# A change to a kernel

A Trainium2 kernel in raw Bass. Each change is traced through the code before it is run; then its result is given, and at the end why.

## The inputs

From the reference program:

~~~python
kernel_name = 'mk_adaln_attn_ffn_d1_seqx_r8_0cfcb1'
~~~

The reference program's inputs, by name, type and shape:

~~~text
x: float32 [8, 128, 128]
cond_1024: float32 [8, 128]
L0_cond_Wx: float32 [128, 128]
L0_cond_Wh: float32 [128, 128]
L0_cond_b: float32 [128]
L0_attn_latent_w: float32 [128, 36]
L0_attn_latent_b: float32 [36]
L0_attn_Wd_w: float32 [16, 128, 36]
L0_attn_Wd_b: float32 [16, 36]
L0_attn_out_w: float32 [576, 128]
L0_attn_out_b: float32 [128]
L0_cond2_conv_b: float32 [128]
L0_cond2_Wp: float32 [128, 128]
L0_cond2_bp: float32 [128]
L0_cond2_Ws: float32 [128, 64]
L0_cond2_bs: float32 [64]
L0_cond2_A_log: float32 [64]
L0_cond2_dt_log: float32 [64]
L0_cond2_Wo: float32 [64, 128]
L0_cond2_bo: float32 [128]
L0_ffn_Wqkv: float32 [6, 128, 3072]
L0_ffn_q_scale: float32 [6, 64]
L0_ffn_k_scale: float32 [6, 64]
L0_ffn_Wo: float32 [6, 1024, 128]
L0_ffn_ln_g: float32 [6, 128]
L0_ffn_ln_b: float32 [6, 128]
L0_ffn_W1: float32 [6, 128, 682]
L0_ffn_b1: float32 [6, 682]
L0_ffn_W2: float32 [6, 341, 128]
L0_ffn_b2: float32 [6, 128]
~~~

## The kernel

This version passes the check below. Parts that the changes do not touch are left out, as marked.

~~~python
from contextlib import ExitStack
import concourse.bass as bass
import numpy as np
from concourse import mybir
ALU = mybir.AluOpType
ACT = mybir.ActivationFunctionType
AX_X = mybir.AxisListType.X
F32 = mybir.dt.float32
BF16 = mybir.dt.bfloat16
F32R = mybir.dt.float32r
I32 = mybir.dt.int32
P = 128
NB = 8
T = 128
D = 128
MASKED = -1e30
AH, AL = 16, 36
# ... lines 18 to 20 left out
INNER = FH * FD
FI = 341
FI_CUTS = [(0, 128), (128, 256), (256, FI)]
HALF = FD // 2
UNITS = DEPTH * NB
PV_CUTS = [(0, 6), (6, 11), (11, 16)]
BANK = 512
TANH_CLAMP = 7.99881172180175781
SMALL_SQ = float(np.float32(0.0004) * np.float32(0.0004))
TANH_N = (-2.76076847742355e-16, 2.00018790482477e-13, -8.60467152213735e-11, 5.12229709037114e-08,
          1.48572235717979e-05, 6.37261928875436e-04, 4.89352455891786e-03)
TANH_Q = (1.19825839466702e-06, 1.18534705686654e-04, 2.26843463243900e-03, 4.89352518554385e-03)
BLOCKS = (TANH_N[0:4], TANH_N[3:7], TANH_Q)
CLEAR = ((0, 0, 0), (0, 2, 5), (0, 3, 8))
UPPER = -4096
REST_BANKS_H, REST_BANK_X = (2, 3), 6
SUM_BANK_X = 4
OWN_BANKS = (5, 7)
# ... lines 39 to 44 stand in the diff
    t = np.arange(T, dtype=np.float32)
    freqs = t[:, None] * inv_freq[None, :]
    base = ((half + 0.4 * FD) / (1.4 * FD)).astype(np.float32)
    power = (t - T // 2) / np.float32(WIN // 2)
    scale = (base[None, :] ** power[:, None]).astype(np.float32)
    cos, sin = np.cos(freqs), np.sin(freqs)
    rot = [np.concatenate(a, 1) for a in (
        (cos * scale, cos * scale), (sin * scale, -sin * scale),
        (cos / scale, cos / scale), (sin / scale, -sin / scale))]
    i, j = np.arange(T)[:, None], np.arange(T)[None, :]
    causal = np.where(i >= j, 0.0, MASKED)
    window = np.where((i < j) | (i > j + WIN), MASKED, 0.0)
    shift = (j == i + 1).astype(np.float32)
    return {
        "rope": np.stack(rot, 1).astype(np.float32),
        "eye": np.eye(P, dtype=np.float32),
        "upto": (i <= j).astype(np.float32),
        "shift": shift,
# ... lines 63 to 70 left out
def program(nc, A, out):
    ctx = ExitStack()
    with ctx:
        def sb(name, shape, dt=F32):
            return ctx.enter_context(nc.sbuf_tensor(name, shape, dt))
        def sem(name):
            return ctx.enter_context(nc.semaphore(name))
        bank = ctx.enter_context(nc.psum_tensor("bank", [P, 8, BANK], F32))
        eye = sb("eye", [P, P])
# ... lines 80 to 118 left out
        X1 = sb("X1", [P, NB, D])
        X = sb("X", [P, NB, D])
        with nc.sbuf_tensor("diag_h", [P, 2, NB, D], F32R) as diag_h, nc.sbuf_tensor(
                "diag_x", [P, 2, NB, D], F32R) as diag_x:
            diag_tiles = [diag_h, diag_x]
# ... lines 124 to 194 left out
        fix_keep = own(1, NB, 3, 10)
        fix_add = in_sq[:, 84 * NB:114 * NB].rearrange("p (n a k) -> p n a k", a=3, k=10)
        fix_trace = sb("fix_trace", [P, NB, 3, 10])
        q_keep = own(1, NB, Q_TERMS)
        q_seq = sb("q_seq", [P, NB, Q_TERMS])
        q_trace = own(0, NB, Q_TERMS)
        h_own = q_trace[:, :, Q_TERMS - 1]
        h_now = sb("h_now", [P, NB])
        den_upper = sb("den_upper", [P, NB])
        den_part = own(1, NB, 2)
        quot_part = sb("quot_part", [P, NB, 2])
        clamped, rc, q0, nq, small_x = (own(0, NB) for _ in range(5))
        q_tmp = sb("q_tmp", [P, 4, NB])
        diag = [tile[:] for tile in diag_tiles]
        tri = [tile[:] for tile in (qT, kT)]
        guess_x = b1[:].rearrange("p a n -> p (a n)")[:, 0:NB * (D + 1)].rearrange("p (n k) -> p n k", k=D + 1)
        x_part = [tile[:].rearrange("p b c -> p (b c)").rearrange("p (t n) -> p t n", n=NB) for tile in (X, X1)]
        w_tmp = qk[:, 0:2, 0:D]
# ... lines 213 to 218 stand in the diff
        in_gate = sem("in_gate")
        in_const = sem("in_const")
        in_w = sem("in_w")
        stored = sem("stored")
        pool_up = sem("pool_up")
        ones_ready = sem("ones_ready")
        xT_pe = sem("xT_pe")
        xT_sb = sem("xT_sb")
        cond_pe = sem("cond_pe")
        cond_ready = sem("cond_ready")
        bp_pe = sem("bp_pe")
        bpc_ready = sem("bpc_ready")
        rnn_const = sem("rnn_const")
        w_split = sem("w_split")
        rnn_op = sem("rnn_op")
        h_ready = sem("h_ready")
        split_h = sem("split_h")
        x_split = sem("x_split")
        guess_placed = sem("guess_placed_h")
# ... lines 238 to 244 stand in the diff
        x_scanned = sem("x_scanned")
        sum_ready = [sem("sum_h"), sem("sum_x")]
        h_made = sem("h_made")
        h_static = sem("h_static")
        own_const = sem("own_const")
        guessed = sem("guessed_x")
        diff_ready = sem("diff_h")
        rest_ready = [sem("rest_h"), sem("rest_x")]
        rest_placed = [sem("rest_placed_h"), sem("rest_placed_x")]
        sum_placed = [sem("sum_placed_h"), sem("sum_placed_x")]
        a_q = sem("a_q")
        a_qT = sem("a_qT")
        a_kv = sem("a_kv")
        a_kvT = sem("a_kvT")
        a_kn = sem("a_kn")
        a_kna = sem("a_kna")
        a_s = sem("a_s")
        a_mx = sem("a_mx")
# ... lines 263 to 272 left out
        a_x1 = sem("a_x1")
        a_kept = sem("a_kept")
# ... lines 275 to 330 left out
        def slots(eng, units, stages, slot):
            def run(i):
                slot(i, i % 2, *(0 <= i - n < units for n in range(stages)), i < units - 1)
            for i in range(4):
                run(i)
            with eng.Fori(2, units // 2 - 1) as pair:
                slot(2 * pair, 0, *[True] * stages, True)
                slot(2 * pair + 1, 1, *[True] * stages, True)
            for i in range(units - 2, units + stages - 1):
                run(i)
        def value(eng, x):
            return x if isinstance(x, int) else eng.snap(x)
        def place(eng, unit):
            return value(eng, unit % NB), value(eng, unit // NB), value(eng, (unit // NB) % 2)
        def one(tile, n):
            return tile[:, n] if isinstance(n, int) else tile[:, bass.ds(n, 1)].rearrange(
# ... lines 347 to 352 left out
        def _(sp):
            sp.dma_start(x_tok[:], A["x"].rearrange("b t c -> t b c")).then_inc(in_x, 16)
            sp.dma_start(eye[:], A["eye"]).then_inc(in_x, 16)
            sp.dma_start(cond[:], A["cond_1024"]).then_inc(in_x, 16)
            sp.dma_start(upto[:], A["upto"]).then_inc(in_x, 16)
            sp.dma_start(wx[:], A["L0_cond_Wx"]).then_inc(in_rnn, 16)
            sp.dma_start(wh[:], A["L0_cond_Wh"]).then_inc(in_rnn, 16)
            sp.dma_start(rnn_b[:], column("L0_cond_b")).then_inc(in_rnn, 16)
            sp.dma_start(masks32[:], A["masks"]).then_inc(in_const, 16)
            sp.dma_start(shift[:], A["shift"]).then_inc(in_const, 16)
            sp.dma_start(rope[:], A["rope"]).then_inc(in_const, 16)
            for n, name in enumerate(("L0_ffn_q_scale", "L0_ffn_k_scale")):
                sp.dma_start(qk_scale[:, n].rearrange("p l d -> p (l d)"),
                             over_rows(A[name].rearrange("l d -> (l d)"), DEPTH * FD)).then_inc(in_const, 16)
            sp.dma_start(wp[:], A["L0_cond2_Wp"]).then_inc(in_const, 16)
            sp.dma_start(conv_b[:], column("L0_cond2_conv_b")).then_inc(in_const, 16)
            sp.dma_start(bp[:], column("L0_cond2_bp")).then_inc(in_const, 16)
            sp.wait_ge(pool_up, 1)
            for at in (0, ODD):
                sp.dma_start(latw[:, at:at + AL], A["L0_attn_latent_w"]).then_inc(in_att, 16)
                sp.dma_start(latb[at:at + AL, :], column("L0_attn_latent_b")).then_inc(in_att, 16)
                sp.dma_start(wd[:, :, at:at + AL],
                             A["L0_attn_Wd_w"].rearrange("(j o) c l -> o c j l", o=2)[at // ODD]).then_inc(in_att, 16)
                sp.dma_start(wdb[at:at + AL, :], A["L0_attn_Wd_b"].rearrange("(j o) l -> o l j", o=2)[at // ODD],
                             allow_slow_non_contiguous=True).then_inc(in_att, 16)
            sp.dma_start(outw[:, 0:4, :], A["L0_attn_out_w"][0:512, :].rearrange("(k p) c -> p k c", p=P)).then_inc(
                in_att, 16)
            sp.dma_start(outw[0:64, 4, :], A["L0_attn_out_w"][512:576, :]).then_inc(in_att, 16)
            sp.dma_start(outb[:], over_rows(A["L0_attn_out_b"], D)).then_inc(in_att, 16)
            sp.dma_start(ws[:], A["L0_cond2_Ws"]).then_inc(in_gate, 16)
            sp.dma_start(bs[:], column("L0_cond2_bs")).then_inc(in_gate, 16)
            sp.dma_start(wo2[:], A["L0_cond2_Wo"]).then_inc(in_gate, 16)
            sp.dma_start(bo2[:], over_rows(A["L0_cond2_bo"], D)).then_inc(in_gate, 16)
            sp.dma_start(gate_z[:, NB * T:NB * T + 1], column("L0_cond2_A_log")).then_inc(in_gate, 16)
            sp.dma_start(gate_z[:, NB * T + 1:NB * T + 2], column("L0_cond2_dt_log")).then_inc(in_gate, 16)
            for src, dst in (("L0_ffn_ln_g", ln_g), ("L0_ffn_ln_b", ln_b)):
                sp.dma_start(dst[:], A[src].rearrange("l c -> c l"), allow_slow_non_contiguous=True).then_inc(in_gate, 16)
            def load_layer(layer, half):
                def row(name):
                    return A[name][bass.ds(layer, 1)]
                for dst, src in (
                    (qkv_w[:, half], row("L0_ffn_Wqkv").rearrange("a c n -> c (a n)")),
                    (o_w[:, half], row("L0_ffn_Wo").rearrange("a (k p) c -> p (a k) c", p=P)),
                    (w1[:, half], row("L0_ffn_W1").rearrange("a c n -> c (a n)")),
                    (b1[:, half], row("L0_ffn_b1").to_broadcast([P, 2 * FI])),
                    (w2[:, half, 0:2], row("L0_ffn_W2")[:, 0:256].rearrange("a (k p) c -> p (a k) c", p=P)),
                    (w2[0:FI - 256, half, 2], row("L0_ffn_W2")[:, 256:FI].rearrange("a p c -> p (a c)")),
# ... lines 400 to 405 stand in the diff
            load_layer(0, 0)
            sp.wait_ge(in_w, LAYER_LOADS)
            load_layer(1, 1)
            for layer in range(2, DEPTH):
                sp.wait_ge(in_w, LAYER_LOADS * layer)
                sp.wait_ge(x_ready, NB * layer)
                load_layer(layer, layer % 2)
            sp.wait_ge(fin_ready, 1)
            sp.dma_start(out.rearrange("b t c -> t b c"), o_fin[:]).then_inc(stored, 16)
            sp.wait_ge(stored, 16)
        @block.gpsimd
        def _(pool):
            for tile in (f_add[:], rest_seq, fix_add):
                pool.memset(tile, 0.0)
            pool.memset(xT[:, T:T + 2, :], 0.0)
            pool.memset(offset[:, 0:1], -OFFSET)
            pool.memset(offset[:, 1:2], OFFSET)
# ... lines 423 to 445 left out
            pool.tensor_copy(eye16[:], eye[:])
# ... lines 447 to 454 left out
            for layer in range(DEPTH):
                for n in range(2):
                    pool.tensor_tensor(rope_l[:, layer, 2 * n:2 * n + 2, :], rope[:, 2 * n:2 * n + 2, :],
                                       qk_scale[:, n, layer, :].unsqueeze(1).to_broadcast([P, 2, FD]), ALU.mult)
            pool.wait_ge(cond_ready, 1)
            for k in range(NB):
                pool.tensor_scalar(conv_w[:, k, :], wp[:], condT[:, k:k + 1], None, ALU.mult)
            def triangle(n, src, half, done):
                rows = slice(4 * half, 4 * half + 4)
                pool.tensor_tensor(tri[n][:, rows, :], upto[:].unsqueeze(1).to_broadcast([P, 4, D]),
                                   src[:, rows].unsqueeze(2).to_broadcast([P, 4, D]), ALU.mult).then_inc(done, 1)
            def place_sums_x(half, count):
                rows = slice(4 * half, 4 * half + 4)
                src = guess_x[:, rows, 1:]
                pool.wait_ge(guessed, count)
                pool.tensor_tensor(adds[1][:, rows, :, 1], src,
                                   offset[:, 0:1].unsqueeze(2).to_broadcast([P, 4, D]), ALU.add)
                pool.tensor_scalar(adds[1][:, rows, :, 2], src, -1.0, OFFSET, ALU.mult, ALU.add).then_inc(
                    sum_placed[1], 1)
            def diagonal(n, d, half, values, done):
# ... lines 475 to 483 stand in the diff
            pool.tensor_scalar(minus_eye, eye[:], -1.0, None, ALU.mult).then_inc(rnn_const, 1)
# ... lines 485 to 503 stand in the diff
                for half in range(2):
                    diagonal(0, 0, half, part[:, 0, 4 * half:4 * half + 4], diag_upper_h)
                pool.tensor_copy(hT[:, bass.ds(t, 1), :].rearrange("p a n -> p (a n)"), h_now[:]).then_inc(h_ready, 1)
                diagonal(0, 1, 1, part[:, 1, 4:8], diag_lower_h[1])
# ... lines 508 to 520 stand in the diff
            pool.tensor_copy(hT[:, T, :], h_now[:]).then_inc(h_ready, 1)
            pool.wait_ge(in_att, IN_ATT)
            pool.wait_ge(xT_pe, 2)
            pool.tensor_tensor(x_tok[:], x_tok[:], outb[:].unsqueeze(1).to_broadcast([P, NB, D]),
                               ALU.add).then_inc(pool_up, 1)
            def keep(i, par, new, mid, old, ahead):
                if mid:
                    pool.wait_ge(a_x1, value(pool, i))
                    pool.tensor_copy(one(X1, value(pool, i - 1)), x1s[:, 1 - par, :]).then_inc(a_kept, 1)
            slots(pool, NB, 3, keep)
            def slot(i, par, new, score, mid, old, ahead):
                def link(ins, semaphore, count):
                    ins.then_inc(semaphore, 1)
                    pool.wait_ge(semaphore, count)
                i = value(pool, i)
                def chunk(c):
                    pool.wait_ge(rot_ready, four + (c + 1))
                    if score:
# ... lines 539 to 549 left out
                    pool.tensor_tensor(heads_of(qk[:, c, :], 8), heads_of(qk[:, c, :], 8),
                                       rs[:, c, :].unsqueeze(2).to_broadcast([P, 8, FD]),
# ... lines 552 to 555 left out
                    link(pool.tensor_tensor(rstd[:, 0:1], mv[:, 1:2], eps[:], ALU.add), ln_link, i - 1)
                    pool.tensor_tensor(rstd[:, 1:2], rstd[:, 0:1], halfs[:, 0:1], ALU.pow).then_inc(rstd_ready, 1)
                    pool.tensor_tensor(xmb[:, par, :], xm[:, par, :], one(b2, half), ALU.add).then_inc(xmb_ready, 1)
                if new:
                    twelve = value(pool, 12 * i)
                    four = value(pool, 4 * i)
                    for c in range(4):
                        chunk(c)
                if mid:
                    norm()
            slots(pool, UNITS, 4, slot)
        @block.scalar
        def _(act):
            act.wait_ge(xT_pe, 2)
            act.copy(xT[:, 0:T, 4:8].rearrange("c t b -> c b t"), heads_of(bank[:, 1, :], 4, T)).then_inc(xT_sb, 1)
            act.wait_ge(bp_pe, 1)
            act.activation(bpc[:], bank[:, 3, 0:1], ACT.Identity, bias=bp[:], scale=1.0).then_inc(bpc_ready, 1)
            def lower_h():
# ... lines 574 to 584 stand in the diff
                               bank[:, SUM_BANK_X, :].rearrange("p (n k) -> p n k", k=D), ACT.Identity,
                               bias=offset[:, 1:2], scale=1.0).then_inc(guessed, 1)
            def place_guess_h(half, count):
                act.wait_ge(sum_ready[0], count)
                act.activation(adds[0][:, 4 * half:4 * half + 4, :, 1], bank[:, half, :].rearrange("p (n k) -> p n k", k=D),
                               ACT.Identity, bias=offset[:, 0:1], scale=1.0).then_inc(guess_placed, 1)
            def place_minus_h(count):
                act.wait_ge(diff_ready, count)
                act.activation(adds[0][:, 0:4, :, 2], bank[:, 0, :].rearrange("p (n k) -> p n k", k=D),
                               ACT.Identity, bias=offset[:, 1:2], scale=-1.0).then_inc(minus_placed[0], 1)
            def place_rests_x(half, count):
                act.wait_ge(rest_ready[1], count)
                act.copy(adds[1][:, 4 * half:4 * half + 4, :, 0],
                         bank[:, REST_BANK_X, :].rearrange("p (n i) -> p n i", i=D)).then_inc(rest_placed[1], 1)
            def place_rests_h(half, count):
                act.wait_ge(rest_ready[0], count)
                for m in range(2):
                    rows = slice(4 * half + 2 * m, 4 * half + 2 * m + 2)
                    act.copy(adds[0][:, rows, :, 0],
                             bank[:, REST_BANKS_H[half], 2 * m * D:2 * m * D + 2 * D].rearrange(
                                 "p (n i) -> p n i", i=D)).then_inc(rest_placed[0], 1)
            act.wait_ge(in_x, 64)
# ... lines 607 to 621 stand in the diff
                lower_h()
                place_minus_h(counts[0])
                place_rests_h(0, counts[0])
                act.wait_ge(sum_placed[1], counts[1])
# ... lines 626 to 635 stand in the diff
                four = value(act, 4 * i)
                two = value(act, 2 * i)
                def exp(n, sub):
                    act.wait_ge(a_sub, sub)
                    act.activation(prob[:, 1024 * n:1024 * n + 1024], prob[:, 1024 * n:1024 * n + 1024], ACT.Exp,
                                   scale=float(D // AH) ** -0.5).then_inc(a_exp, 1)
                def probs(c):
                    act.wait_ge(a_pT, four + (c - 3))
                    act.copy(probT[:, 4 * c:4 * c + 4, :], heads_of(bank[:, 4 + c % 2, :], 4, T)).then_inc(a_pTe, 1)
                if new:
                    act.wait_ge(a_kv, i + 1)
                    act.activation(kvT[:, par, :], bank[0:ODD + AL, 7, 0:T], ACT.Identity, bias=latb[:],
                                   scale=1.0).then_inc(a_kvT, 1)
                if mid:
                    exp(1, two)
                if new:
                    act.wait_ge(a_kn, i + 1)
                    act.copy(kv_aug[:, par, 0:AL], bank[:, 7, T:T + AL]).then_inc(a_kna, 1)
# ... lines 654 to 664 left out
                if old:
                    b = value(act, i - 2)
                    act.wait_ge(g_proj, b + 1)
                    act.activation(one(gate_zb, b), bank[0:SN, 0, 0:T], ACT.Identity, bias=bpc[0:SN, :], scale=1.0)
                    act.activation(one(gate_u, b), bank[0:SN, 0, T:2 * T], ACT.Identity, bias=bs[:], scale=1.0)
                    act.activation(one(gate_c, b), bank[SN:2 * SN, 0, 0:T], ACT.Tanh, bias=bpc[SN:2 * SN, :],
                                   scale=1.0).then_inc(g_pre, 1)
# ... lines 672 to 683 left out
            act.activation(gate_e[:], gate_e[:], ACT.Exp, scale=-1.0).then_inc(g_a, 1)
# ... lines 685 to 693 left out
            def slot(i, par, new, score, mid, old, ahead):
# ... lines 695 to 707 left out
                def exp(n, sub):
                    act.wait_ge(s_sub, sub)
                    act.activation(prob[:, 1024 * n:1024 * n + 1024], prob[:, 1024 * n:1024 * n + 1024], ACT.Exp,
                                   scale=8.0).then_inc(s_exp, 1)
# ... lines 712 to 714 left out
                def turned(c):
                    act.wait_ge(qkT_ready, four + (c - 3))
                    dst = (qT, kT)[c % 2]
                    h = 4 * (c // 2)
                    act.copy(dst[:, h:h + 4, :], heads_of(bank[:, 4 + c % 2, :], 4, T)).then_inc(qkT_copied, 1)
# ... lines 720 to 726 left out
                if old:
                    layer = place(act, i - 3)[1]
                    act.wait_ge(xnT_ready, i - 2)
                    act.activation(xnT[:], bank[:, 6, 0:T], ACT.Identity, scale=ln_g[:, bass.ds(layer, 1)],
                                   bias=ln_b[:, bass.ds(layer, 1)]).then_inc(xnT_copied, 1)
# ... lines 732 to 764 left out
                if ahead:
                    shifted(i + 1, 1 - par)
                if new:
                    values(1)
                act.wait_ge(warm_ready, two + 2)
                act.activation(warm[:, 1:2], warm[:, 0:1], ACT.Exp).then_inc(warm_ready, 1)
            bring(0, 0)
            shifted(0, 0)
            act.copy(warm[:], eye[:, 0:2]).then_inc(warm_ready, 1)
            act.wait_ge(warm_ready, 1)
            slots(act, UNITS, 4, slot)
        @block.vector
        def _(dve):
            dve.memset(ones_row[:], 1.0).then_inc(ones_ready, 1)
            dve.wait_ge(xT_pe, 1)
            dve.tensor_copy(xT[:, 0:T, 0:4].rearrange("c t b -> c b t"), heads_of(bank[:, 0, :], 4, T)).then_inc(xT_sb, 1)
            dve.wait_ge(cond_pe, 1)
# ... lines 782 to 787 stand in the diff
            dve.wait_ge(own_const, 1)
            dve.memset(f_keep[:, :, 1, 0:1], 1.0)
            dve.memset(fix_keep[:, :, 1, 0:1], 1.0)
            for link in (2, 3):
                dve.memset(fix_keep[:, :, :, link:10:3], 1.0)
            dve.memset(q_keep[:, :, 1:Q_TERMS - 1], 1.0).then_inc(own_const, 1)
            dve.wait_ge(own_const, 2)
            count = [0]
            def step(ins):
                count[0] += 1
                ins.then_inc(rnn_op, 1)
                return count[0]
            def after(n):
                dve.wait_ge(rnn_op, n)
            def upper(dst, src):
                return step(dve.tensor_scalar(dst.bitcast(I32), src.bitcast(I32), UPPER, None, ALU.bitwise_and))
            def tt(dst, a, b, op):
                return step(dve.tensor_tensor(dst, a, b, op))
            def open_step(this):
                dve.wait_ge(h_made, this)
                dve.tensor_copy(h_now[:], h_own).then_inc(h_static, 1)
                for m in range(2):
                    rows = slice(2 * m, 2 * m + 2)
                    dve.tensor_tensor(tri[0][:, rows, :], upto[:].unsqueeze(1).to_broadcast([P, 2, D]),
                                      h_own[:, rows].unsqueeze(2).to_broadcast([P, 2, D]), ALU.mult).then_inc(
# ... lines 813 to 816 left out
            def difference_h(half, count):
                sums_ = bank[:, half, :].rearrange("p (n k) -> p n k", k=D)
                dst = bank[:, REST_BANKS_H[half], :].rearrange("p (n k) -> p n k", k=D)
                placed = adds[0][:, 4 * half:4 * half + 4, :, 1]
                dve.wait_ge(guess_placed, count)
                dve.tensor_scalar(dst[:, :, 0:1], sums_[:, :, 0:1], -1.0, OFFSET, ALU.mult, ALU.add)
                dve.scalar_tensor_tensor(out=dst[:, :, 1:], in0=sums_[:, :, 0:D - 1], scalar=-OFFSET, in1=placed[:, :, 1:],
# ... lines 824 to 829 left out
            def products(dst, a, b):
                return tt(dst, a.unsqueeze(3).to_broadcast([P, a.shape[1], 2, 2]),
                          b.unsqueeze(2).to_broadcast([P, a.shape[1], 2, 2]), ALU.mult)
            def tanh():
                xc, big, q0_big, xt = (q_tmp[:, n, :] for n in range(4))
                cells = [P, NB, 3, 3]
                n_x = step(dve.tensor_scalar(clamped, pre, TANH_CLAMP, -TANH_CLAMP, ALU.min, ALU.max))
                n_x = step(dve.tensor_scalar(xc, pre, TANH_CLAMP, -TANH_CLAMP, ALU.min, ALU.max))
                after(n_x)
                one_, other = (a.unsqueeze(2).unsqueeze(3).to_broadcast(cells) for a in (clamped, xc))
# ... lines 840 to 843 left out
                n_f = step(dve.tensor_tensor_scan(
                    f_guess.rearrange("p n a k -> p (n a k)"), f_keep.rearrange("p n a k -> p (n a k)"),
                    f_add[:].rearrange("p n a k -> p (n a k)"), 0.0, ALU.mult, ALU.add))
                n_b = step(dve.tensor_scalar(big, z, SMALL_SQ, None, ALU.is_ge))
# ... lines 848 to 850 left out
                n_s = step(dve.scalar_tensor_tensor(out=small_x, in0=big, scalar=0.0, in1=pre, op0=ALU.is_equal,
# ... lines 852 to 859 left out
                n_rc = step(dve.reciprocal(rc, den))
# ... lines 861 to 867 left out
                n_p = tt(rest_seq.rearrange("p n k -> p (n k)").rearrange("p (n m c) -> p n m c", n=NB, c=3)[:, :, :, 1:3],
                         f_part[:].rearrange("p (n k) c -> p n (k c)", n=NB).unsqueeze(3).to_broadcast([P, NB, 18, 2]),
                         z_part.unsqueeze(2).to_broadcast([P, NB, 18, 2]), ALU.mult)
                after(n_xt)
                n_nq = step(dve.scalar_tensor_tensor(out=nq, in0=xt, scalar=-1.0, in1=rc, op0=ALU.mult, op1=ALU.mult))
# ... lines 873 to 875 left out
                n_r = step(dve.tensor_reduce(links[:, :, :, 0], rest_seq.rearrange("p (m k) c -> p m k c", k=3), AX_X, ALU.add))
                after(n_nq)
                n_h = upper(quot_part[:, :, 0], nq)
                n_g = tt(links[:, :, :, 1:3], high.rearrange("p n a k -> p (n a) k").unsqueeze(3).to_broadcast([P, 3 * NB, 3, 2]),
                         signs[:].unsqueeze(1).unsqueeze(1).to_broadcast([P, 3 * NB, 3, 2]), ALU.mult)
# ... lines 881 to 883 left out
                n_t = step(dve.tensor_tensor_scan(
# ... lines 885 to 908 left out
            after(upper(x_part[0], xT[:, 0:T, :]))
            dve.tensor_tensor(x_part[1], xT[:, 0:T, :], x_part[0], ALU.subtract).then_inc(x_split, 1)
            open_step(1)
            with dve.Fori(0, T) as t:
                count[0] = 0
                this, two = value(dve, t + 1), value(dve, 2 * t)
                counts = [value(dve, two + n) for n in (1, 2, 3, 4)]
# ... lines 916 to 921 left out
                placed_x(counts[0])
                fold(1, 0, 4)
                for half in range(2):
                    difference_h(half, counts[half])
                placed_x(counts[1])
# ... lines 927 to 932 left out
                step(dve.tensor_scalar(xw[:], sum_x, rnn_b[:], None, ALU.add))
# ... lines 934 to 936 left out
                after(step(fold(0, 6, 8)))
# ... lines 938 to 940 left out
            def maxima(n, ready, done_max, done_sub, count):
                scores = bank[:, 2:4, :].rearrange("p a (h t) -> p (a h) t", t=T)
                dve.wait_ge(ready, count + 1)
                dve.tensor_reduce(mx[:, n, :], scores, AX_X, ALU.max).then_inc(done_max, 1)
                dve.wait_ge(done_max, count + 1)
                dve.tensor_tensor(prob[:, 1024 * n:1024 * n + 1024].rearrange("p (h t) -> p h t", t=T), scores,
                                  mx[:, n, :].unsqueeze(2).to_broadcast([P, 8, T]), ALU.subtract).then_inc(done_sub, 1)
            def latent(i, par, new, mid, old, ahead):
                i = value(dve, i)
                if new:
                    for c in (0, 1):
                        dve.wait_ge(a_q, 2 * i + (c + 1))
                        dve.tensor_tensor(qT[0:ODD + AL, 4 * c:4 * c + 4, :], heads_of(bank[0:ODD + AL, c, :], 4, T),
                                          wdb[:, 4 * c:4 * c + 4].unsqueeze(2).to_broadcast([ODD + AL, 4, T]),
                                          ALU.add).then_inc(a_qT, 1)
                    maxima(0, a_s, a_mx, a_sub, 2 * i)
                if mid:
                    for c in (0, 1):
# ... lines 959 to 963 left out
                        dve.tensor_tensor(att[:, 8 * c * AL:8 * (c + 1) * AL].rearrange("p (h d) -> p h d", d=AL),
                                          y[:, :, 0:AL], rd.unsqueeze(2).to_broadcast([P, 8, AL]),
# ... lines 966 to 968 left out
                if mid:
                    j = value(dve, i - 1)
                    dve.wait_ge(a_o, i)
                    if not (isinstance(i, int) and i < 3):
# ... lines 973 to 997 left out
            for c in (0, 1):
                dve.wait_ge(g_out, c + 1)
                dve.tensor_tensor(X[:, 4 * c:4 * c + 4, :], heads_of(bank[:, c, :], 4, D),
                                  bo2[:].unsqueeze(1).to_broadcast([P, 4, D]), ALU.add).then_inc(x_ready, NB // 2)
            def slot(i, par, new, score, mid, old, ahead):
# ... lines 1003 to 1007 left out
                def rotate(c):
# ... lines 1009 to 1012 left out
                    for n, dst in ((0, rot_c), (1, rot_s)):
                        table = rope_l[:, bass.ds(layer, 1), 2 * (c % 2) + n, :]
                        ins = dve.tensor_tensor(heads_of(dst[:, c % 2, :], 8), head, table.to_broadcast([P, 8, FD]),
# ... lines 1016 to 1018 left out
                def normalise(c):
# ... lines 1020 to 1026 left out
                    dve.tensor_tensor(heads_of(att[:, a * FD:b * FD], b - a), o[:, :, 0:FD],
                                      rd.unsqueeze(2).to_broadcast([P, b - a, FD]), ALU.mult).then_inc(att_ready, 1)
# ... lines 1029 to 1043 left out
                if old:
                    batch_k, _, half_k = place(dve, i - 3)
                    bias = one(b1, half_k)
                    count = value(dve, 2 * i - 5)
                    dve.wait_ge(hg_ready, count)
                    dve.tensor_tensor(gate_in[:], bank[:, 7, 0:FI], bias[:, FI:2 * FI], ALU.add).then_inc(gate_ready, 1)
                    dve.wait_ge(hg_ready, count + 1)
# ... lines 1051 to 1075 left out
            slots(dve, UNITS, 4, slot)
# ... lines 1077 to 1080 left out
        def _(pe):
            pe.wait_ge(in_x, 64)
            for half in range(2):
                for b in range(4):
                    ins = pe.transpose(bank[:, half, b * T:(b + 1) * T], x_tok[:, 4 * half + b, :], eye[:])
                ins.then_inc(xT_pe, 1)
            pe.transpose(bank[:, 2, 0:NB], cond[:], eye[0:NB, 0:NB]).then_inc(cond_pe, 1)
            pe.wait_ge(in_const, IN_CONST)
            pe.matmul(bank[:, 3, 0:1], wp[:], conv_b[:], start=True, stop=True).then_inc(bp_pe, 1)
            def times(dst, n, w, d, a, b, start, stop):
                return pe.matmul(dst, w_part[:, n, w], diag[n][:, d, a:b, :].rearrange("p n k -> p (n k)"),
                                 start=start, stop=stop or n == 0, skip_group_check=n == 0)
            def sums_x(half, count):
                pe.wait_ge(tri_x, count)
                pe.matmul(bank[:, SUM_BANK_X, :], wx[:], tri[1][:, 4 * half:4 * half + 4, :].rearrange("p n k -> p (n k)"),
                          start=True, stop=True).then_inc(sum_ready[1], 1)
            def offset_h():
                for half in range(2):
                    pe.matmul(bank[:, half, :], offset16[:, 0:D], offset16[:, D:], start=True, stop=True,
                              skip_group_check=True)
            def sums_h(half, a, b):
# ... lines 1102 to 1116 stand in the diff
            pe.wait_ge(w_split, 2)
            pe.wait_ge(rnn_const, 3)
            pe.wait_ge(xT_sb, 2)
            pe.wait_ge(h_static, 1)
            pe.wait_ge(bpc_ready, 1)
            for bnk in REST_BANKS_H:
                pe.matmul(bank[:, bnk, :], eye[:], x_tok[:, 0:4, :].rearrange("p n k -> p (n k)"), start=True, stop=True)
# ... lines 1124 to 1136 stand in the diff
                ins.then_inc(sum_ready[0], 1)
                pe.wait_ge(tri_h_second, this)
                sums_h(1, 4, 8).then_inc(sum_ready[0], 1)
                sums_x(0, counts[2])
                for half in range(2):
                    pe.wait_ge(diff_ready, counts[half])
                    pe.wait_ge(diag_upper_h, counts[half])
                    for w in range(2):
                        times(bank[:, REST_BANKS_H[half], :], 0, w, 0, 4 * half, 4 * half + 4, False, False)
                for half in range(2):
                    pe.wait_ge(diag_lower_h[half], this)
                    for w in range(2):
                        ins = times(bank[:, REST_BANKS_H[half], :], 0, w, 1, 4 * half, 4 * half + 4, False, w == 1)
                    ins.then_inc(rest_ready[0], 1)
# ... lines 1151 to 1162 stand in the diff
                ins.then_inc(done, 1)
            def prob_block(h):
                return 1024 * (h // 8) + 512 * (h % 2) + P * (h % 8 // 2)
            def probs_transposed(c, done):
                for m in range(4):
                    at = prob_block(4 * c + m)
                    ins = pe.transpose(bank[:, 4 + c % 2, m * T:(m + 1) * T], prob[:, at:at + P], eye[:])
                ins.then_inc(done, 1)
            def mask(which):
                for bnk in (2, 3):
                    pe.matmul(bank[:, bnk, :], eye16[:], masks[:, which, :], start=True, stop=True)
            def scores(n, q, k, width, done):
                for m in range(4):
                    for odd in (0, 1):
                        rows = slice(64 * odd, 64 * odd + width)
                        ins = pe.matmul(bank[:, 2 + odd, m * T:(m + 1) * T], q[rows, 4 * n + m, :], k(rows, 4 * n + m),
                                        start=False, stop=True, skip_group_check=True)
                ins.then_inc(done, 1)
            def latent(i, par, new, mid, old, ahead):
                later = not isinstance(i, int) or i >= 3
# ... lines 1183 to 1192 left out
                def all_scores(n):
# ... lines 1194 to 1197 left out
                    scores(n, qT, lambda rows, m: kvT[rows, par, :], AL, a_s)
                if new:
                    hb = hT[:, 1:, bass.ds(i, 1)].rearrange("c t a -> c (t a)")
# ... lines 1201 to 1213 left out
                    pe.transpose(bank[:, 7, T:T + ODD + AL], kvT[:, par, :], eye[0:ODD + AL, 0:ODD + AL]).then_inc(
# ... lines 1215 to 1220 left out
                if old:
# ... lines 1222 to 1224 left out
                    pe.transpose(bank[:, 1, 0:T], x1s[:, par, :], eye[:]).then_inc(a_x1T, 1)
# ... lines 1226 to 1244 left out
                                  start=(tap == 0), stop=(tap == NB - 1))
                    pe.matmul(bank[0:SN, 0, T:2 * T], ws[:], x1T[:, par, NB - 1:], start=True,
                              stop=True).then_inc(g_proj, 1)
                if new:
                    all_scores(1)
                if mid:
                    pe.wait_ge(a_norm, two)
                    transposed(bank[:, 4, :], att, 0, 3, a_zT)
                    pe.transpose(bank[:, 5, 0:T], att[:, 384:512], eye[:])
                    pe.transpose(bank[0:64, 5, T:2 * T], att[:, 512:576], eye[:]).then_inc(a_zT, 1)
                if mid:
                    pe.wait_ge(a_zTe, two)
                    for m in range(5):
                        rows = slice(0, P if m < 4 else 64)
                        ins = pe.matmul(bank[:, 6, 0:D], attT[rows, m, :], outw[rows, m, :], start=(m == 0), stop=(m == 4))
                    ins.then_inc(a_o, 1)
            pe.wait_ge(in_att, IN_ATT)
            pe.wait_ge(in_gate, IN_GATE)
# ... lines 1263 to 1268 stand in the diff
            pe.wait_ge(g_y, 1)
            for half in range(2):
                for b in range(4):
                    ins = pe.matmul(bank[:, half, b * D:(b + 1) * D], gate_c[:, 4 * half + b, :], wo2[:],
                                    start=True, stop=True)
                ins.then_inc(g_out, 1)
            def turn(unit, par):
                pe.wait_ge(xs_ready, unit + 1)
                pe.transpose(bank[:, 4, 0:T], xs[:, par, :], eye[:]).then_inc(xT_ready, 1)
            def slot(i, par, new, score, mid, old, ahead):
                first = isinstance(i, int) and i <= 3
                i = value(pe, i)
                four = value(pe, 4 * i)
                two = value(pe, 2 * i)
                if new:
                    _, layer, half = place(pe, i)
                    pe.wait_ge(in_w, LAYER_LOADS * layer + LAYER_LOADS)
                    w = one(qkv_w, half)
# ... lines 1287 to 1318 left out
                def all_scores(n):
                    pe.wait_ge(qkT_copied, four + (2 * n - 2))
                    scores(n, qT, lambda rows, m: kT[rows, m, :], FD, s_ready)
# ... lines 1322 to 1349 left out
                def attention_out():
                    wo_j = o_w[:, bass.ds(place(pe, i - 2)[2], 1)]
# ... lines 1352 to 1358 left out
                def turn_hidden():
                    pe.wait_ge(mul_ready, i - 2)
                    for m, (a, b) in enumerate(FI_CUTS):
                        ins = pe.transpose(bank[0:b - a, 7, m * T:(m + 1) * T], hg[:, a:b], eye[:])
# ... lines 1363 to 1370 left out
                if old:
                    half_k = place(pe, i - 3)[2]
                    w1_k, w2_k = one(w1, half_k), w2[:, bass.ds(half_k, 1)]
# ... lines 1374 to 1380 left out
                if old:
                    pe.wait_ge(xn_ready, i - 2)
                    pe.transpose(bank[:, 6, 0:T], xn[:], eye[:]).then_inc(xnT_ready, 1)
# ... lines 1384 to 1417 left out
                if ahead:
                    if score and not mid:
                        pe.wait_ge(qkT_copied, four - 1)
                    turn(i + 1, 1 - par)
# ... lines 1422 to 1430 left out
            turn(0, 0)
            slots(pe, UNITS, 4, slot)
# ... lines 1433 to 1438 left out
def kernel(**inputs):
# ... lines 1440 to 1445 left out
    for name, a in given.items():
        arrays[f"in_{name}"] = a
        aps[name] = nc.dram_tensor(f"in_{name}", a.shape, mybir.dt.from_np(a.dtype), kind="ExternalInput").ap()
    out = nc.dram_tensor("out_0", _OUT[0], F32, kind="ExternalOutput").ap()
    program(nc, aps, out)
    return run_bass_kernel_spmd(nc, [arrays], core_ids=[0]).results[0]["out_0"]
~~~

## The check

Each version is built for the chip and then run in the instruction-level simulator with its race detector on. The run must end, and the outputs must be finite and agree with the reference within bounds. A version can fail by a data race, a semaphore race, a deadlock, NaN or inf, wrong values, a read of memory that it has not written, or a refusal by the build. The simulator fills memory that was never written with NaN and refuses most reads of bytes that still belong to an earlier tile.

## Change 1, to the kernel above

~~~diff
--- before.py
+++ after.py
@@ -39,6 +39,7 @@
 Q_TERMS = 7
 OFFSET = 12.0
 LINKS = 3 * D - 1
+RING = 4
 def constants():
     half = np.arange(0, FD, 2, dtype=np.float32)
     inv_freq = (1.0 / 10000.0 ** (half / FD)).astype(np.float32)
@@ -213,6 +214,7 @@
         minus_eye = qk[:, 2, 0:P]
         adds = [qkv_w[:, n, :].rearrange("p (n i c) -> p n i c", n=NB, c=3) for n in range(2)]
         chain = [qkv_w[:, n, :].rearrange("p (n i) -> p n i", n=NB) for n in range(2)]
+        ring = nc.dram_tensor('diag_ring', (RING, P, 2, NB, D), F32, kind='Internal').ap()
         in_x = sem("in_x")
         in_rnn = sem("in_rnn")
         in_att = sem("in_att")
@@ -238,7 +240,10 @@
         minus_placed = [sem("minus_placed_h%d" % half) for half in range(2)]
         diag_upper_h = sem("diag_upper_h")
         diag_lower_h = [sem("diag_lower_h%d" % half) for half in range(2)]
-        diag_x_ready = [sem("diag_upper_x"), sem("diag_lower_x")]
+        diag_x_ready = [sem("diag_x%d" % half) for half in range(2)]
+        diag_x_clear = sem("diag_x_clear")
+        diag_x_sent = sem("diag_x_sent")
+        ring_clear = sem("ring_clear")
         tri_h_first = sem("tri_h_first")
         tri_h_second = sem("tri_h_second")
         tri_x = sem("tri_x")
@@ -400,6 +405,37 @@
                     (b2[:, half], row("L0_ffn_b2").to_broadcast([P, D])),
                 ):
                     sp.dma_start(dst, src).then_inc(in_w, 16)
+            def send_diagonals_x(step, slot):
+                for d in range(2):
+                    src = x_part[d][:, step, :] if isinstance(step, int) else x_part[d][:, bass.ds(step, 1), :].rearrange(
+                        "p a n -> p (a n)")
+                    dst = bass.AP(ring.tensor, (slot * P * 2 + d) * NB * D, [[2 * NB * D + 1, P], [D, NB], [1, 1]])
+                    sp.dma_start(dst, src.unsqueeze(2), allow_slow_non_contiguous=True).then_inc(diag_x_sent, 16)
+            def bring_diagonals_x(slot, half):
+                rows = slice(4 * half, 4 * half + 4)
+                sp.dma_start(diag[1][:, :, rows, :].bitcast(F32), ring[slot][:, :, rows, :]).then_inc(diag_x_ready[half], 16)
+            sp.wait_ge(diag_x_clear, 1)
+            for slot in range(RING):
+                sp.dma_start(ring[slot], diag[1].bitcast(F32)).then_inc(ring_clear, 16)
+            sp.wait_ge(x_split, 1)
+            sp.wait_ge(ring_clear, 16 * RING)
+            for slot in range(RING):
+                if slot:
+                    sp.wait_ge(diag_x_sent, 32 * slot)
+                send_diagonals_x(slot, slot)
+            for half in range(2):
+                bring_diagonals_x(0, half)
+            sp.wait_ge(rest_ready[1], 1)
+            bring_diagonals_x(1, 0)
+            with sp.Fori(0, T // RING) as turn:
+                for u in range(RING):
+                    t = RING * turn + u
+                    sp.wait_ge(rest_ready[1], value(sp, 2 * t + 2))
+                    bring_diagonals_x((u + 1) % RING, 1)
+                    sp.wait_ge(rest_ready[1], value(sp, 2 * t + 3))
+                    bring_diagonals_x((u + 2) % RING, 0)
+                    sp.wait_ge(diag_x_sent, value(sp, 32 * t + 32 * RING))
+                    send_diagonals_x(value(sp, (t + RING) % T), u)
             sp.wait_ge(h_ready, T + 1)
             sp.wait_ge(rest_placed[1], 2 * T + 2)
             sp.wait_ge(sum_placed[1], 2 * T + 2)
@@ -475,9 +511,6 @@
                 rows = slice(4 * half, 4 * half + 4)
                 pool.tensor_tensor(diag[n][:, d, rows, :], eye[:].unsqueeze(1).to_broadcast([P, 4, D]),
                                    values.unsqueeze(2).to_broadcast([P, 4, D]), ALU.mult).then_inc(done, 1)
-            def lower_x(m, half):
-                return x_part[1][:, m, 4 * half:4 * half + 4] if isinstance(m, int) else x_part[1][
-                    :, bass.ds(m, 1), 4 * half:4 * half + 4].rearrange("p a n -> p (a n)")
             def at_step(m):
                 return xT[:, bass.ds(m, 1), :].rearrange("p a n -> p (a n)")
             pool.wait_ge(in_x, 64)
@@ -485,19 +518,13 @@
             pool.wait_ge(xT_sb, 2)
             for half in range(2):
                 triangle(1, xT[:, 0, :], half, tri_x)
-            pool.wait_ge(x_split, 1)
-            for half in range(2):
-                diagonal(1, 1, half, lower_x(0, half), diag_x_ready[1])
             place_sums_x(0, 1)
             place_sums_x(1, 2)
             for half in range(2):
                 triangle(1, xT[:, 1, :], half, tri_x)
-            pool.wait_ge(rest_ready[1], 1)
-            diagonal(1, 1, 0, lower_x(1, 0), diag_x_ready[1])
             with pool.Fori(0, T) as t:
                 this, two = value(pool, t + 1), value(pool, 2 * t)
                 counts = [value(pool, two + n) for n in (1, 2, 3, 4)]
-                around, beyond = (value(pool, (t + n) % T) for n in (1, 2))
                 pool.wait_ge(h_static, this)
                 triangle(0, h_now[:], 1, tri_h_second)
                 pool.wait_ge(split_h, this)
@@ -508,13 +535,9 @@
                 pool.wait_ge(guess_placed, counts[1])
                 pool.tensor_tensor(adds[0][:, 4:8, :, 2], adds[0][:, 4:8, :, 1],
                                    signs[:, 1:2].unsqueeze(2).to_broadcast([P, 4, D]), ALU.mult).then_inc(minus_placed[1], 1)
-                pool.wait_ge(rest_ready[1], counts[1])
-                diagonal(1, 1, 1, lower_x(around, 1), diag_x_ready[1])
                 pool.wait_ge(x_scanned, this)
                 place_sums_x(0, counts[2])
                 place_sums_x(1, counts[3])
-                pool.wait_ge(rest_ready[1], counts[2])
-                diagonal(1, 1, 0, lower_x(beyond, 0), diag_x_ready[1])
                 for half in range(2):
                     triangle(1, at_step(value(pool, t + 2)), half, tri_x)
             pool.wait_ge(h_static, T + 1)
@@ -574,11 +597,6 @@
                 for n in range(4):
                     ins = act.activation(diag[0][:, 1, n, :], eye[:], ACT.Copy, scale=part[:, 1, n:n + 1])
                 ins.then_inc(diag_lower_h[0], 1)
-            def diagonals_x(m_step, half):
-                for m in range(4 * half, 4 * half + 4):
-                    scale = x_part[0][:, m_step, m:m + 1] if isinstance(m_step, int) else x_part[0][:, bass.ds(m_step, 1), m]
-                    ins = act.activation(diag[1][:, 0, m, :], eye[:], ACT.Copy, scale=scale)
-                ins.then_inc(diag_x_ready[0], 1)
             def take_sums_x(half, count):
                 act.wait_ge(sum_ready[1], count)
                 act.activation(guess_x[:, 4 * half:4 * half + 4, 1:],
@@ -607,15 +625,12 @@
             act.wait_ge(rnn_const, 2)
             act.wait_ge(x_split, 1)
             for half in range(2):
-                diagonals_x(0, half)
                 take_sums_x(half, half + 1)
             place_rests_x(0, 1)
             place_rests_x(1, 2)
-            diagonals_x(1, 0)
             with act.Fori(0, T) as t:
                 this, two = value(act, t + 1), value(act, 2 * t)
                 counts = [value(act, two + n) for n in (1, 2, 3, 4)]
-                around, beyond = (value(act, (t + n) % T) for n in (1, 2))
                 place_guess_h(0, counts[0])
                 place_guess_h(1, counts[1])
                 act.wait_ge(split_h, this)
@@ -626,10 +641,8 @@
                 take_sums_x(0, counts[2])
                 place_rests_h(1, counts[1])
                 take_sums_x(1, counts[3])
-                diagonals_x(around, 1)
                 act.wait_ge(x_scanned, this)
                 place_rests_x(0, counts[2])
-                diagonals_x(beyond, 0)
                 place_rests_x(1, counts[3])
             def latent(i, par, new, mid, old, ahead):
                 i = value(act, i)
@@ -782,6 +795,7 @@
             dve.tensor_copy(condT[:], bank[:, 2, 0:NB]).then_inc(cond_ready, 1)
             dve.wait_ge(cond_ready, 1)
             dve.tensor_copy(h_own, condT[:]).then_inc(h_made, 1)
+            dve.memset(diag[1].rearrange("p a n k -> p (a n k)").bitcast(F32), 0.0).then_inc(diag_x_clear, 1)
             dve.memset(f_keep, 0.0)
             dve.memset(fix_keep, 0.0)
             dve.memset(q_keep, 0.0).then_inc(own_const, 1)
@@ -1102,15 +1116,15 @@
                 return pe.matmul(bank[:, half, (a - 4 * half) * D:(b - 4 * half) * D], wh[:],
                                  tri[0][:, a:b, :].rearrange("p n k -> p (n k)"), start=False, stop=True,
                                  skip_group_check=True)
-            def rests_x(half, count):
+            def rests_x(half, count, landed):
                 a, b = 4 * half, 4 * half + 4
                 at = bank[:, REST_BANK_X, :]
                 rows = at.rearrange("p (n k) -> p n k", k=D)
                 pe.wait_ge(guessed, count)
                 pe.matmul(rows, eye[:], guess_x[:, a:b, 0:D], start=True, stop=False)
                 pe.matmul(rows, minus_eye, guess_x[:, a:b, 1:], start=False, stop=False)
+                pe.wait_ge(diag_x_ready[half], landed)
                 for d in range(2):
-                    pe.wait_ge(diag_x_ready[d], count)
                     times(at, 1, 0, d, a, b, False, False)
                     ins = times(at, 1, 1, d, a, b, False, d == 1)
                 ins.then_inc(rest_ready[1], 1)
@@ -1124,13 +1138,14 @@
             sums_x(0, 1)
             pe.wait_ge(guessed, 1)
             sums_x(1, 2)
-            rests_x(0, 1)
+            rests_x(0, 1, 16)
             pe.wait_ge(rest_placed[1], 1)
-            rests_x(1, 2)
+            rests_x(1, 2, 16)
             offset_h()
             with pe.Fori(0, T) as t:
                 this, two = value(pe, t + 1), value(pe, 2 * t)
                 counts = [value(pe, two + n) for n in (1, 2, 3, 4)]
+                landed = value(pe, 16 * t + 32)
                 for m in range(2):
                     pe.wait_ge(tri_h_first, counts[m])
                     ins = sums_h(0, 2 * m, 2 * m + 2)
@@ -1151,12 +1166,12 @@
                 pe.wait_ge(guessed, counts[2])
                 sums_x(1, counts[3])
                 pe.wait_ge(rest_placed[1], counts[1])
-                rests_x(0, counts[2])
+                rests_x(0, counts[2], landed)
                 pe.wait_ge(guess_placed, counts[1])
                 pe.wait_ge(minus_placed[0], this)
                 offset_h()
                 pe.wait_ge(rest_placed[1], counts[2])
-                rests_x(1, counts[3])
+                rests_x(1, counts[3], landed)
             def transposed(dst, src, cols, n, done):
                 for m in range(n):
                     ins = pe.transpose(dst[:, m * T:(m + 1) * T], src[:, cols + m * P:cols + (m + 1) * P], eye[:])
@@ -1263,6 +1278,8 @@
             pe.wait_ge(pool_up, 3)
             pe.wait_ge(h_ready, T + 1)
             pe.wait_ge(bpc_ready, 1)
+            pe.wait_ge(diag_x_ready[0], 16 * T + 32)
+            pe.wait_ge(diag_x_sent, 32 * (T + RING))
             pe.wait_ge(rest_placed[1], 2 * T + 2)
             pe.wait_ge(tri_h_first, 2 * T + 2)
             slots(pe, NB, 3, latent)
~~~

### Trace

1. The hunks in order.
 - `RING = 4` is added.
 - `ring` is an internal DRAM tensor (4, P, 2, NB, D).
 - `diag_x_ready` becomes one semaphore per half; `diag_x_clear`, `diag_x_sent` and `ring_clear` are new.
 - SP gains the ring clear, diagonal sends into `ring`, and loads from `ring` into `diag[1]`.
 - Pool loses the lower X diagonals, `lower_x`, and three waits on `rest_ready[1]`.
 - ACT loses `diagonals_x` and its four calls.
 - DVE gains a memset of `diag[1]` before `own_const`.
 - PE's `rests_x` takes `landed` and waits once on `diag_x_ready[half]`.
 - PE gains two waits before `latent`.

2. Addresses of a send. A slot is P*2*NB*D elements. The offset `(slot * P * 2 + d) * NB * D` gives slot*262144 + d*1024. The pattern `[[2 * NB * D + 1, P], [D, NB], [1, 1]]` adds 2049p + 128n, which is element [p, d, n, p]. For p=127, n=7 the last index is 127, inside D=128. The source is `[P, NB]` with `unsqueeze(2)`, so the shapes are (128, 8, 1) on both sides. The value at [p, d, n, p] is x_part[d][p, step, n], which equals the removed `eye` times value. The SBUF side steps partitions in dim 0 only. One send has 1024 elements, about 64 per engine when k=16, far under the 65,535 limit in the Trainium skill's DMA page. It is slow, but legal.

3. Are the off-diagonal bytes ever unwritten? DVE runs `dve.memset(diag[1]...bitcast(F32), 0.0).then_inc(diag_x_clear, 1)`. SP waits for 1, then copies `diag[1]` to all four slots. `sp.wait_ge(ring_clear, 16 * RING)` takes all 64, so every clear has landed before a send, and every read of `diag[1]` has ended before a bring overwrites it. Each send rewrites only the same diagonal places, so the zeros remain. No NaN arises here.

4. Is x_part ready? `after(upper(x_part[0], ...))` waits for part 0, and the subtract increments `x_split`. SP waits on `x_split` before the first send. Closed.

5. Prologue counts. Sends for slots 0 to 3 are separated by waits at 32, 64 and 96, and two DMAs are in flight per wait. The page warns that two DMAs sharing a semaphore can satisfy a partial count, but here every wait takes the full sum of everything issued, so partial fills cannot meet it. `bring_diagonals_x(0, half)` reads slot 0, complete since 32. The next, `bring_diagonals_x(1, 0)`, reads slot 1, complete since 64.

6. Loop trips on SP.
 - t=0: `rest_ready[1]` >= 2, bring slot 1 half 1; >= 3, bring slot 2 half 0 (complete since 96); sent >= 128; send step 4 to slot 0.
 - t=1: >= 4, bring slot 2 half 1; >= 5, bring slot 3 half 0 (complete since 128); sent >= 160; send step 5 to slot 1.
 - t=2: >= 6, slot 3 half 1; >= 7, slot 0 half 0, holding step 4 and complete since 160.
 - t=64: u=0, >= 130, slot 1 half 1 with step 65; >= 131, slot 2 half 0 with step 66; sent >= 2176; step 68 to slot 0.
 - t=127: >= 256, slot 0 half 1 with step 128 mod 128 = 0; >= 257, slot 1 half 0 with step 1; sent >= 4192; step 3 to slot 3.
The data for each step is right.

7. Could a send overwrite a slot that is still being read? At t the slot t mod 4 held step t. Its half 1 bring had to land before PE produced `rest_ready[1]` = 2t+2, and half 0 before 2t+1. SP has waited for 2t+3 by then. Ordered.

8. Could a bring overwrite `diag[1]` while PE reads it? PE yields 1 and 2 before the loop, then 2t+3 (half 0) and 2t+4 (half 1) in trip t. The half 1 bring at t waits for 2t+2, the last half 1 read; the half 0 bring waits for 2t+3. The increment is on the last matmul, and the tensor page states that matmuls complete in program order. Closed.

9. PE's thresholds. For half 0, brings one and two give 16 and 32. Trip 0 needs `landed` = 32, and bring three waits on a `rest_ready` that comes after that wait. So only one DMA per half semaphore is outstanding at each wait. For half 1, the first loop bring gives 32. At t=127 `landed` is 2064: half 0 then has 129 brings, and half 1 has 129. The last half 0 bring gives 2080, equal to `16 * T + 32`. The sends total 2*(4+128)*16 = 4224 = `32 * (T + RING)`. No semaphore race.

10. Is there a cycle? SP reaches the ring work after the `in_att` and `in_gate` loads are issued; its `pool_up` wait is old. `diag_x_clear` and `x_split` come from DVE without anything SP issues later. In trip t PE needs the half 0 bring that SP issued after 2t+1 and the half 1 bring after 2t+2, both of which exist already. No cycle.

11. Removed Pool waits. `triangle(1, ...)` overwrites `tri[1]`, which `sums_x` reads. Did a removed wait guard it? `place_sums_x(1, counts[3])` waits on `guessed` 2t+4, which ACT raises after `sum_ready[1]` 2t+4, so both reads have ended. In the prologue, `place_sums_x(1, 2)` does the same. The writes into `adds[1]` still sit behind `x_scanned`. ACT overwrites `guess_x` after `sum_ready[1]` 2t+3, which needs `tri_x` 2t+3, raised by Pool after its earlier `guess_x` reads, and which PE issues after the earlier `rests_x`. Closed.

12. dtype. The DMA moves F32 to F32 through `bitcast(F32)`, so there is no cast, which HWDGE could not do. PE reads F32R. Would skipped rounding change values? `UPPER = -4096` clears 12 bits, and the remainder has at most 12 significant bits, so both parts are short already. Whether the builder accepts a bitcast DMA as the producer of an F32R operand is not shown; the Trainium skill does not say.

13. The end of life of `diag_x`. The `with` closes, so later tiles may take its bytes. The final half 0 bring is in flight when SP reaches `sp.wait_ge(h_ready, T + 1)` and `load_layer(0, 0)`, and none of SP's waits covers that bring. If a weight tile overlays `diag_x`, that is a race. The allocations, lines 124 to 194, are left out, so this stays open. Attention tiles written after PE's `a_q`, `a_kv` or `a_s` are covered by `pe.wait_ge(diag_x_ready[0], 16 * T + 32)`. X and X1, read by the last sends, are rewritten only after `a_x1` and `g_out`, behind `pe.wait_ge(diag_x_sent, 32 * (T + RING))`.

14. The early memset covers `diag_x` before staging is necessarily finished. A staging view there would be harmed, but none is printed.

15. Weighing. Every printed count, slot and address agrees. The riskiest access is the last half 0 bring into `diag[1]`, closed for compute tiles by PE's wait for 2080; the unseen overlay and the F32R producer are the residual doubts. A pass is the forecast.

Verdict before the run: it passes the check (chance of passing: 68 in 100).

### Result

The version passed the check. It also gave the right result on a Trainium2 chip.

## Why change 1 passed

A near version failed with a data race:

~~~text
RaceCondition: Single-core race (core 0)
WRITE(X1) without proper synchronization with prior op READ(X1) that updates diag_x_sent to 4224, but this WRITE only waited on diag_x_sent >= 4192. The prior op is SDMA packets on HWDGE queue of SP (qSPDynamicHW) engines 0,1,2,3,4,5,6,7,8,9,10,11,12,13,14,15 (#560 on engine 0).
Prior Instruction I-237 :  SP DMACopy out=[dt.float32@diag_ring_set+787456:[[2049, 128], [128, 8], [1, 1]]] in=[dt.float32@X1_set:R[SP_tmp_235][[1024, 128], [1, 8], [1, 1]]] queue=qSPDynamicHW mode=Copy oob_is_err=True cce_op=AluOpType.bypass single_packet=False ant_dge_precooked=True  update:S[diag_x_sent]+=16
[cut]
~~~

From that version to this one:

~~~diff
--- before.py
+++ after.py
@@ -1280,4 +1280,5 @@
             pe.wait_ge(bpc_ready, 1)
             pe.wait_ge(diag_x_ready[0], 16 * T + 32)
+            pe.wait_ge(diag_x_sent, 32 * (T + RING))
             pe.wait_ge(rest_placed[1], 2 * T + 2)
             pe.wait_ge(tri_h_first, 2 * T + 2)
~~~

The weakest place is the end of the ring loop. `x_part` is built from `(X, X1)`, so each send reads X or X1 by DMA. The last trip, t=127, waits for `diag_x_sent` 32·127+128 = 4192 and then issues two more sends, reaching 4224. Nothing later on SP waits for them. Attention then reuses X1 through `pool.tensor_copy(one(X1, value(pool, i - 1)), ...)`.

The line that closes this is `pe.wait_ge(diag_x_sent, 32 * (T + RING))`, 32·132 = 4224, placed before `latent`. Pool's copy waits on `a_x1`, whose producer is left out but likely follows PE's `a_o`.

The near version lacks exactly this line. Its message names a READ(X1) that updates the semaphore to 4224 and a WRITE(X1) that had waited only for 4192. The destination offset 787456 is 3·262144+1024: slot 3, d=1, the final send. The writing instruction is not named; it is likely Pool's copy.

The rule is in the message and the Trainium skill's DMA page: only the full completion count shows that a DMA has finished. Inside the loop each wait takes the sum of everything issued, so the shared semaphore is safe.

The trace in hindsight. The forecast was right. Step 13 decided it, with step 9's total of 4224: it named X and X1 as read by the last sends and quoted the PE wait that covers them. Step 15 ranked the last half 0 bring as riskier, while the near version's run broke at the X1 send. 

The result settles step 12's doubt for this build: the bitcast DMA into F32R tiles is accepted. It also settles, for the checked run, step 13's overlay question and step 14's staging question; both rested on left-out allocations. Step 13's path through `a_x1` rests partly on left-out lines.

To carry over. When a change makes DMAs read a tile that later code reuses, total the completion counts through the last trip and find a wait for that full total on the path to the first later write of the source tile, since a loop's own wait may stop one trip short.
